# A change to a kernel

A Trainium2 kernel in raw Bass. Each change is traced through the code before it is run; then its result is given, and at the end why.

## The inputs

From the reference program:

~~~python
kernel_name = 'mk_xattn_seq_d2_seqx_r8_e36e69'
~~~

The reference program's inputs, by name, type and shape:

~~~text
x: float32 [64, 128, 128]
ctx_1024: float32 [64, 77, 128]
mask_Bx1xSxS2_fk0: float32 [64, 1, 128, 77]
L0_xattn_Wq: float32 [128, 128]
L0_xattn_bq: float32 [128]
L0_xattn_Wk: float32 [128, 128]
L0_xattn_bk: float32 [128]
L0_xattn_Wv: float32 [128, 128]
L0_xattn_bv: float32 [128]
L0_xattn_Wo: float32 [128, 128]
L0_xattn_bo: float32 [128]
L0_xattn_gamma: float32 [128]
L0_xattn_beta: float32 [128]
L1_xattn_attn_norm_w: float32 [128]
L1_xattn_to_qkv_w: float32 [128, 3072]
L1_xattn_to_out_w: float32 [1024, 128]
L1_xattn_persist_mem: float32 [16, 16, 64]
L1_xattn_mem_pool_norm_w: float32 [128]
L1_xattn_to_mem_tokens_w: float32 [128, 128]
L1_xattn_ff_norm_w: float32 [128]
L1_xattn_ff_w1: float32 [128, 682]
L1_xattn_ff_b1: float32 [682]
L1_xattn_ff_w2: float32 [341, 128]
L1_xattn_ff_b2: float32 [128]
~~~

## The kernel

This version passes the check below. Parts that the changes do not touch are left out, as marked.

~~~python
from contextlib import ExitStack
from functools import partial
import numpy as np
import concourse.bass as bass
from concourse import mybir
ALU = mybir.AluOpType
ACT = mybir.ActivationFunctionType
F32 = mybir.dt.float32
BF16 = mybir.dt.bfloat16
F32R = mybir.dt.float32r
AX_X = mybir.AxisListType.X
B, S, D = 64, 128, 128
S2 = 77
H = 16
HD0 = D // H
GROUP = 4
DH = 64
INNER = H * DH
PAIRS = H // 2
SEG = 64
NSEG = S // SEG
NPM, NM = 16, 16
PRE = 1 + NPM
KEYS = SEG + PRE
VW = DH + 1
DFF = 341
FCH = 3
FROWS = [128, 128, DFF - 256]
LN_EPS, RMS_EPS = 1e-5, 1.1920929e-07
CLAMP = 50.0
BANK = 512
NEG = -1e30
QK = ("q0", "k0", "q1", "k1")
def banks(ctx, nc, psum, stage, first_bank, n_banks, tasks, same_bank=()):
    names = [t[0] for t in tasks]
    steps_on = [n > 0 and name not in same_bank for n, name in enumerate(names)]
    place = [sum(steps_on[:n + 1]) % n_banks for n in range(len(names))]
    fills = [ctx.enter_context(nc.semaphore(f"{stage}_bank{first_bank + n}_filled")) for n in range(n_banks)]
    def in_bank_of(task):
        n = names.index(task)
        users = [m for m in range(len(names)) if place[m] == place[n]]
        return users, users.index(n)
    def at(task):
        return psum[:, first_bank + place[names.index(task)], :]
    def fill(task):
        return fills[place[names.index(task)]]
    def is_filled(task, seq):
        users, position = in_bank_of(task)
        return fill(task), seq * len(users) + (position + 1)
    def is_free(task, seq):
        users, position = in_bank_of(task)
        _, read, k, per_seq = tasks[users[position - 1]]
        if position > 0:
            return read, seq * per_seq + k
        return read, 0 if first(seq) else seq * per_seq + (k - per_seq)
    return at, fill, is_filled, is_free
def steps(semaphore, *names):
    return semaphore, lambda name, seq: seq * len(names) + (names.index(name) + 1)
def wait(eng, signal_count):
    signal, count = signal_count
    if not (isinstance(count, int) and count <= 0):
        eng.wait_ge(signal, count)
def passed(eng, signal):
    eng.sem_inc(signal, 1)
def first(seq):
    return isinstance(seq, int) and seq == 0
def build(nc, x, ctx_in, mask, Wq, bq, Wk, bk, Wv, bv, Wo, bo, gamma, beta, attn_norm_w, to_qkv_w,
          to_out_w, persist_mem, mem_pool_norm_w, to_mem_tokens_w, ff_norm_w, ff_w1, ff_b1, ff_w2, ff_b2,
          c_ident, c_rope, c_headmask, c_causal, c_shift, c_select, c_stack, out):
    with ExitStack() as ctx:
        def sb(name, shape, dt=F32):
            return ctx.enter_context(nc.sbuf_tensor(name, shape, dt))
        def sem(name):
            return ctx.enter_context(nc.semaphore(name))
        psum = ctx.enter_context(nc.psum_tensor("psum", [128, 8, BANK], F32))
        memv_dram = nc.dram_tensor("memv_dram", (B, INNER), F32, kind="Internal").ap()
        wq, wk, wv, wo = (sb(n, [D, D]) for n in ("wq", "wk", "wv", "wo"))
        wqkv = sb("wqkv", [D, 3 * INNER])
        wqkv_hi, wqkv_lo = (sb(n, [D, 3 * INNER], F32R) for n in ("wqkv_hi", "wqkv_lo"))
        wout = sb("wout", [128, PAIRS, D])
        wmem = sb("wmem", [D, D])
        w1 = sb("w1", [D, 2 * DFF])
        w2 = sb("w2", [128, FCH, D])
        cols = sb("cols", [128, 12])
        BQ, BK, BV, NW, PW, FW = range(6)
        ff_bias = sb("ff_bias", [128, 2, FCH])
        half_bg = sb("half_bg", [128, FCH])
        bo_rep, ga_rep, be_rep, b2_rep = (sb(n, [128, D]) for n in ("bo_rep", "ga_rep", "be_rep", "b2_rep"))
        ident = sb("ident", [128, 128])
        ident_b = sb("ident_b", [128, 128], BF16)
        rope = sb("rope", [128, 2, DH])
        headmask, head_bias = (sb(n, [128, 2, GROUP]) for n in ("headmask", "head_bias"))
        causal_b = sb("causal_b", [128, SEG], BF16)
        select_b = sb("select_b", [128, H * NSEG, KEYS], BF16)
        stack_b = sb("stack_b", [128, SEG], BF16)
        shift_b = sb("shift_b", [128, SEG], BF16)
# ... lines 97 to 109 left out
        VB = 4 * HD0 + 40
        v0 = sb("v0", [S2, 4, 4, VB])
# ... lines 112 to 125 left out
        qpad = sb("qpad", [128, PAIRS, NSEG, 2, SEG])
        kall = sb("kall", [128, PAIRS, NSEG, KEYS])
        memk = sb("memk", [128, B, PAIRS])
        vall = [sb(f"vall{s}", [KEYS, H * VW]) for s in range(NSEG)]
        mx = sb("mx", [128, PAIRS * NSEG])
        mt = sb("mt", [128, 2, 2, PAIRS * NSEG], BF16)
# ... lines 132 to 140 left out
        half_gate = sb("half_gate", [128, FCH, S])
        tanh_gate = sb("tanh_gate", [128, FCH, S])
        ug = sb("ug", [128, FCH, S])
        sT = sb("sT", [128, FCH, S])
        x1b = sb("x1b", [S, D])
        out_sb = sb("out_sb", [S, D])
        ctx_all = sb("ctx_all", [S2, B, D])
        stage = sb("stage", [128, H * NSEG * KEYS])
        stage2 = sb("stage2", [128, 3 * SEG])
        ones = sb("ones", [S2, 1])
        nhalf = sb("nhalf", [128, 1])
        pm_sb = sb("pm_sb", [NPM, INNER])
        pool_T = sb("pool_T", [D, B])
        pool_n = sb("pool_n", [B, 3, D])
        pool_st = sb("pool_st", [B, 4])
        pool_nT = sb("pool_nT", [D, B])
        memT = sb("memT", [D, B])
        memv = sb("memv", [B, INNER])
        w_in = sem("w_in")
        ctx_all_in = sem("ctx_all_in")
        pm_v_in = sem("pm_v_in")
        zeros_step = sem("zeros_step")
        zeros_set = sem("zeros_set")
        consts_cast = sem("consts_cast")
        setup_pe, setup_act, setup_dve, setup_pool = sem("setup_pe"), sem("setup_act"), sem("setup_dve"), sem("setup_pool")
        memv_stored = sem("memv_stored")
        dve_passed, pool_passed, sp_passed = sem("dve_passed"), sem("pool_passed"), sem("sp_passed")
# ... lines 168 to 187 left out
        xnT_hi_ready = sem("xnT_hi_ready")
# ... lines 189 to 225 left out
            *[(f"oT{t}", oT_ready, t + 1, 2) for t in range(2)], ("out", x1_ready, 1, 1), ("hnT", hnT_ready, 1, 1), ("gate", gate_ready, 1, 1), ("lin", sT_ready, 1, 1), ("down", out_ready, 1, 1)])
        cross_steps = steps(cross_step, "rden0", "rden1", "bn", "mean", "y")
        self_steps = steps(self_step, "hi", *[f"rden{t}" for t in range(4)])
        weight_loads = [
            (wq[:], Wq), (wk[:], Wk), (wv[:], Wv), (wo[:], Wo), (wqkv[:], to_qkv_w),
            (wout[:], to_out_w.rearrange("(c p) n -> p c n", p=128)), (wmem[:], to_mem_tokens_w), (w1[:], ff_w1),
            (w2[:, 0:2, :], ff_w2[0:256, :].rearrange("(c p) n -> p c n", p=128)), (w2[0:FROWS[2], 2, :], ff_w2[256:DFF, :]),
            (ident[:], c_ident), (rope[:], c_rope), (headmask[:].rearrange("p a b -> p (a b)"), c_headmask),
            (stage2[:, 0:SEG], c_causal), (stage2[:, SEG:2 * SEG], c_stack), (stage2[:, 2 * SEG:3 * SEG], c_shift),
            (stage[:], c_select), (pm_sb[:].rearrange("n (h d) -> n h d", h=H), persist_mem.rearrange("h n d -> n h d")),
        ]
        weight_loads += [(cols[:, n:n + 1], v.rearrange("(p a) -> p a", a=1))
                         for n, v in ((BQ, bq), (BK, bk), (BV, bv), (NW, attn_norm_w), (PW, mem_pool_norm_w), (FW, ff_norm_w))]
        for part in range(2):
            for c in range(FCH):
                lo = part * DFF + 128 * c
                weight_loads.append((ff_bias[0:FROWS[c], part, c:c + 1],
                                     ff_b1[lo:lo + FROWS[c]].rearrange("(p a) -> p a", a=1)))
        weight_loads += [(t[:], v.rearrange("(a n) -> a n", a=1).broadcast_to([128, D]))
                         for t, v in ((bo_rep, bo), (ga_rep, gamma), (be_rep, beta), (b2_rep, ff_b2))]
        WEIGHTS_IN = 16 * len(weight_loads)
        def columns(name):
            lo = INNER * (name[0] == "k") + BANK * int(name[1])
            return slice(lo, lo + BANK)
        block = ctx.enter_context(nc.Block())
        def pipeline(eng, body):
            body(0, None, None)
            body(1, 0, None)
            body(2, 1, 0)
            with eng.Fori(1, B - 2) as i:
                body(i + 2, i + 1, i)
            body(None, B - 1, B - 2)
            body(None, None, B - 1)
        @block.sync
        def _(sp):
            sp.dma_start(ctx_all[:], ctx_in.rearrange("b s d -> s b d")).then_inc(ctx_all_in, 16)
            for dst, src in weight_loads:
                sp.dma_start(dst, src).then_inc(w_in, 16)
            sp.wait_ge(zeros_set, 2)
            for s in range(NSEG):
                sp.dma_start(vall[s][SEG + 1:KEYS, 0:H * VW].rearrange("n (h w) -> n h w", h=H)[:, :, 0:DH],
                             persist_mem.rearrange("h n d -> n h d")).then_inc(pm_v_in, 16)
            sp.wait_ge(setup_act, 7)
            sp.dma_start(memv_dram, memv[:]).then_inc(memv_stored, 16)
            sp.wait_ge(memv_stored, 16)
            def store(f):
                sp.wait_ge(out_ready, f + 1)
                passed(sp, sp_passed)
                sp.dma_start(out[bass.ds(f, 1), :, :].rearrange("b s d -> (b s) d"), out_sb[:]).then_inc(out_stored, 16)
            def body(c, a, f):
                if c is not None:
                    if not first(c):
                        wait(sp, cross_filled("inT", c - 1))
                        passed(sp, sp_passed)
                    wait(sp, (xb_ready, c))
                    passed(sp, sp_passed)
                    sp.dma_start(x_sb[:], x[bass.ds(c, 1), :, :].rearrange("b s d -> (b s) d")).then_inc(inputs_in, 16)
                    sp.dma_start(ctx_sb[:], ctx_in[bass.ds(c, 1), :, :].rearrange("b s d -> (b s) d")).then_inc(inputs_in, 16)
                    sp.dma_start(mask_sb[:], mask[bass.ds(c, 1), :, :, :].rearrange("b u s k -> (b u s) k")).then_inc(inputs_in, 16)
                if a is not None:
                    if not first(a):
                        wait(sp, self_filled("pv3", a - 1))
                        passed(sp, sp_passed)
                    for s in range(NSEG):
                        sp.dma_start(vall[s][SEG:SEG + 1, 0:H * VW].rearrange("n (h w) -> n h w", h=H)[:, :, 0:DH],
                                     memv_dram[bass.ds(a, 1), :].rearrange("b (h d) -> b h d", h=H)).then_inc(memv_in, 16)
                if f is not None and not first(f):
                    store(f - 1)
            pipeline(sp, body)
            store(B - 1)
            sp.wait_ge(out_stored, 16 * B)
        @block.gpsimd
        def _(pool):
            for t in (*vall, qpad, v0, mt, half_gate, tanh_gate):
                nc.gpsimd.memset(t[:], 0.0).then_inc(zeros_step, 1)
            pool.wait_ge(zeros_step, 7)
            nc.gpsimd.memset(ones[:], 1.0)
            nc.gpsimd.memset(nhalf[:], -0.5)
            nc.gpsimd.memset(v0[:, :, :, 4 * HD0:5 * HD0], 1.0)
            for s in range(NSEG):
                nc.gpsimd.memset(vall[s][:, 0:H * VW].rearrange("n (h w) -> n h w", h=H)[:, :, DH:VW], 1.0).then_inc(zeros_step, 1)
            pool.wait_ge(zeros_step, 9)
            for s in range(NSEG):
                mem_col = vall[s][SEG:SEG + 1, 0:H * VW].rearrange("n (h w) -> n h w", h=H)[:, :, DH:VW]
                nc.gpsimd.memset(mem_col, float(NM)).then_inc(zeros_set, 1)
            pool.wait_ge(w_in, WEIGHTS_IN)
            pool.wait_ge(setup_dve, 3)
            nc.gpsimd.tensor_tensor(pool_st[:, 2:3], pool_st[:, 1:2], nhalf[0:B, :], ALU.pow).then_inc(setup_pool, 1)
            pool.wait_ge(setup_act, 7)
            def body(c, a, f):
                def rotated(name):
                    pool.wait_ge(rope_ready, a * 4 + (QK.index(name) + 1))
                    sl = columns(name)
                    nc.gpsimd.tensor_tensor(ra[:, sl], ra[:, sl], rb[:, sl], ALU.add).then_inc(rot_ready, 1)
                def lower(which):
                    rest, lo, width = ((q0T_rest, qmask_lo, S), (k0T_rest, kmask_lo, S2))[which]
                    return nc.gpsimd.tensor_tensor(lo[:], headmask[:, which, :].unsqueeze(2).broadcast_to([D, GROUP, width]),
                                                   rest[:].unsqueeze(1).broadcast_to([D, GROUP, width]), ALU.mult)
                if c is not None:
                    pool.wait_ge(qk0_ready, c + 1)
                    nc.gpsimd.tensor_tensor(q0T_rest[:], q0T[:], q0T_hi[:].bitcast(F32), ALU.subtract)
                    nc.gpsimd.tensor_tensor(k0T_rest[:], k0T[:], k0T_hi[:].bitcast(F32), ALU.subtract).then_inc(rest0_step, 1)
                    pool.wait_ge(rest0_step, c + 1)
                    lower(1)
                if f is not None:
                    pool.wait_ge(ms1_ready, f + 1)
                    nc.gpsimd.tensor_tensor(st1[:, 2:3], st1[:, 0:1], nhalf[:], ALU.pow).then_inc(rms1_ready, 1)
                if c is not None:
                    lower(0).then_inc(lo0_ready, 1)
                if a is not None:
                    for name in QK:
                        rotated(name)
                if a is not None:
                    if not first(a):
                        wait(pool, self_filled("score3", a - 1))
                    mk = memk[:, bass.ds(a, 1), :].rearrange("p b c -> p c b").unsqueeze(2).broadcast_to([128, PAIRS, NSEG, 1])
                    nc.gpsimd.tensor_copy(kall[:, :, :, SEG:SEG + 1], mk).then_inc(memk_ready, 1)
                if f is not None:
                    pool.wait_ge(gate_ready, f + 1)
                    wait(pool, (sT_ready, f))
                    nc.gpsimd.tensor_tensor(ug[:], tanh_gate[:], half_gate[:], ALU.mult).then_inc(tanh_step, 1)
                    pool.wait_ge(tanh_step, f + 1)
                    nc.gpsimd.tensor_tensor(ug[:], ug[:], half_gate[:], ALU.add).then_inc(silu_ready, 1)
                if c is not None:
                    pool.wait_ge(inputs_in, c * 48 + 48)
                    wait(pool, (xn_ready, c))
                    nc.gpsimd.tensor_tensor(xb[:], x_sb[:], bo_rep[:], ALU.add).then_inc(xb_ready, 1)
                if a is not None:
                    pool.wait_ge(xn_ready, a + 1)
                    wait(pool, (x1_ready, a))
                    passed(pool, pool_passed)
                    nc.gpsimd.tensor_scalar(y_keep[:], y[:], 1.0, 0.0, ALU.mult, ALU.add).then_inc(ykeep_ready, 1)
                if f is not None:
                    pool.wait_ge(x1_ready, f + 1)
                    wait(pool, (out_ready, f))
                    nc.gpsimd.tensor_tensor(x1b[:], x1[:], b2_rep[:], ALU.add).then_inc(x1b_ready, 1)
                if c is not None:
                    pool.wait_ge(var0_ready, c + 1)
                    nc.gpsimd.tensor_tensor(st0[:, 3:4], st0[:, 2:3], nhalf[:], ALU.pow).then_inc(rstd0_ready, 1)
                    pool.wait_ge(ms0_ready, c + 1)
                    nc.gpsimd.tensor_tensor(st0[:, 6:7], st0[:, 4:5], nhalf[:], ALU.pow).then_inc(rms0_ready, 1)
            pipeline(pool, body)
        @block.scalar
        def _(act):
            copy = lambda out, in_, **k: nc.scalar.activation(out, in_, ACT.Copy, **k)
            bank = lambda n: psum[:, n, :]
            act.wait_ge(w_in, WEIGHTS_IN)
            for n in range(FCH):
                nc.scalar.mul(half_bg[0:FROWS[n], n:n + 1], ff_bias[0:FROWS[n], 1, n:n + 1], 0.5)
            act.wait_ge(setup_pe, 1)
            copy(pool_T[:], bank(0)[:, 0:B], scale=1.0 / S2).then_inc(setup_act, 1)
            act.wait_ge(setup_pe, 3)
            copy(pool_nT[:], bank(2)[:, 0:B], scale=cols[:, PW:PW + 1]).then_inc(setup_act, 1)
            act.wait_ge(setup_pe, 4)
            copy(memT[:], bank(3)[:, 0:B]).then_inc(setup_act, 1)
            act.wait_ge(setup_pe, 5)
            copy(memk[:].rearrange("p b c -> p c b"), bank(4).rearrange("p (c b) -> p c b", c=PAIRS)).then_inc(setup_act, 1)
            for t in range(2):
                copy(memv[:, BANK * t:BANK * (t + 1)], bank(5 + t)[0:B, :], scale=float(NM)).then_inc(setup_act, 1)
            pk = bank(7)[:, 0:PAIRS * NPM].rearrange("p (c n) -> p c n", c=PAIRS)
            for s in range(NSEG):
                last = copy(kall[:, :, s, SEG + 1:KEYS], pk)
            last.then_inc(setup_act, 1)
            act.wait_ge(zeros_set, 2)
            def body(c, a, f):
                def values(t):
                    wait(act, self_filled(f"v{t}", a))
                    for s in range(NSEG):
                        dst = vall[s][0:SEG, VW * 8 * t:VW * 8 * (t + 1)].rearrange("n (h w) -> n h w", h=8)[:, :, 0:DH]
                        last = copy(dst, self_at(f"v{t}")[SEG * s:SEG * (s + 1), :].rearrange("n (h d) -> n h d", h=8))
                    last.then_inc(v_ready, 1)
                def turned(t):
                    wait(act, self_filled(f"q{t}T", a))
                    for h in range(2):
                        rows = slice(DH * h, DH * (h + 1))
                        last = copy(qpad[rows, 4 * t:4 * t + 4, :, h, :],
                                    self_at(f"q{t}T")[rows, :].rearrange("p (c s i) -> p c s i", c=4, s=NSEG))
                    last.then_inc(q_ready, 1)
                def heads(t):
                    wait(act, ff_filled(f"oT{t}", f))
                    copy(oT[:, 4 * t:4 * t + 4, :].rearrange("p c s -> p (c s)"), ff_at(f"oT{t}")).then_inc(oT_ready, 1)
                def exp_cross(t):
                    act.wait_ge(clip_ready, c * 4 + (t + 1))
                    zt = z0[:, 4 * t:4 * t + 4, :]
                    nc.scalar.activation(zt, zt, ACT.Exp, scale=float(HD0) ** -0.5).then_inc(exp0_ready, 1)
                if c is not None:
                    wait(act, cross_filled("inT", c))
                    wait(act, (z_ready, c * 4))
                    p = cross_at("inT")
                    copy(xT[:], p[:, 0:S])
# ... lines 416 to 435 left out
                if f is not None:
                    wait(act, ff_filled("hnT", f))
                    copy(hnT[:], ff_at("hnT")[:, 0:S], scale=cols[:, FW:FW + 1]).then_inc(hnT_ready, 1)
                if a is not None:
                    values(0)
                if f is not None:
                    wait(act, ff_filled("gate", f))
                    for n in range(FCH):
                        m = FROWS[n]
# ... lines 445 to 454 left out
                if a is not None:
                    turned(1)
                    values(1)
                    for t in range(4):
                        wait(act, self_filled(f"score{t}", a))
                        nc.scalar.activation(probs[:, 2 * t:2 * t + 2, :, :, :].rearrange("k c s h i -> k (c s h i)"),
                                             self_at(f"score{t}")[0:KEYS, :], ACT.Exp, scale=float(DH) ** -0.5).then_inc(probs_ready, 1)
                if c is not None:
                    wait(act, self_filled("xnT", c))
                    copy(xnT_hi[:], self_at("xnT")[:, 0:S], scale=cols[:, NW:NW + 1]).then_inc(xnT_hi_ready, 1)
            pipeline(act, body)
        @block.vector
        def _(dve):
            V = nc.vector
            def then(ins, steps_of, name, seq):
                semaphore, done = steps_of
                ins.then_inc(semaphore, 1)
                wait(dve, (semaphore, done(name, seq)))
            dve.wait_ge(w_in, WEIGHTS_IN)
            for which, bias in ((0, BQ), (1, BK)):
                V.tensor_scalar(head_bias[:, which, :], headmask[:, which, :], cols[:, bias:bias + 1], None, ALU.mult)
            V.tensor_copy(ident_b[:], ident[:])
            V.tensor_copy(causal_b[:], stage2[:, 0:SEG])
            V.tensor_copy(stack_b[:], stage2[:, SEG:2 * SEG])
            V.tensor_copy(shift_b[:], stage2[:, 2 * SEG:3 * SEG])
            V.tensor_copy(select_b[:].rearrange("p n k -> p (n k)"), stage[:])
            V.tensor_copy(wqkv_hi[:], wqkv[:]).then_inc(consts_cast, 1)
            dve.wait_ge(consts_cast, 1)
            V.tensor_tensor(wqkv_lo[:], wqkv[:], wqkv_hi[:].bitcast(F32), ALU.subtract).then_inc(consts_cast, 1)
            dve.wait_ge(setup_pe, 2)
            V.tensor_tensor(bo_rep[:], psum[:, 1, 256:256 + D], bo_rep[:], ALU.add)
            V.tensor_copy(pool_n[:, 0, :], psum[0:B, 1, 0:D]).then_inc(setup_dve, 1)
            dve.wait_ge(setup_dve, 1)
            V.tensor_tensor_reduce(out=pool_n[:, 1, :], in0=pool_n[:, 0, :], in1=pool_n[:, 0, :], scale=1.0, scalar=0.0,
                                   op0=ALU.mult, op1=ALU.add, accum_out=pool_st[:, 0:1]).then_inc(setup_dve, 1)
            dve.wait_ge(setup_dve, 2)
            V.tensor_scalar(pool_st[:, 1:2], pool_st[:, 0:1], 1.0 / D, RMS_EPS, ALU.mult, ALU.add).then_inc(setup_dve, 1)
            dve.wait_ge(setup_pool, 1)
            V.tensor_scalar(pool_n[:, 2, :], pool_n[:, 0, :], pool_st[:, 2:3], None, ALU.mult).then_inc(setup_dve, 1)
            dve.wait_ge(zeros_set, 2)
            def body(c, a, f):
                def rotary(name):
                    wait(dve, self_filled(name, a))
                    sl = columns(name)
                    p = self_at(name).rearrange("n (h d) -> n h d", h=8)
                    V.tensor_tensor(ra[:, sl].rearrange("n (h d) -> n h d", h=8), p,
                                    rope[:, 0, :].unsqueeze(1).broadcast_to([S, 8, DH]), ALU.mult)
                    p = self_at(name).rearrange("n (h e t) -> n h e t", h=8, t=2)[:, :, :, ::-1]
                    V.tensor_tensor(rb[:, sl].rearrange("n (h e t) -> n h e t", h=8, t=2), p,
                                    rope[:, 1, :].rearrange("n (e t) -> n e t", t=2).unsqueeze(1).broadcast_to([S, 8, DH // 2, 2]),
                                    ALU.mult).then_inc(rope_ready, 1)
                def masked(t):
                    wait(dve, cross_filled(f"score{t}", c))
                    V.tensor_tensor(z0[:, 4 * t:4 * t + 4, :], cross_at(f"score{t}")[0:S2, :].rearrange("k (h q) -> k h q", h=4),
                                    wT[:].unsqueeze(1).broadcast_to([S2, 4, S]), ALU.mult).then_inc(z_ready, 1)
                def clamped(t):
                    lim = CLAMP * float(HD0) ** 0.5
                    zt = z0[:, 4 * t:4 * t + 4, :]
                    dve.wait_ge(z_ready, c * 4 + (t + 1))
                    passed(dve, dve_passed)
                    V.tensor_scalar(zt, zt, lim, -lim, ALU.min, ALU.max).then_inc(clip_ready, 1)
                def context_sums(t):
                    wait(dve, cross_filled(f"pv{t}", c))
                    V.reciprocal(rden0[:, t, :], cross_at(f"pv{t}")[:, 0:S]).then_inc(cross_step, 1)
# ... lines 519 to 525 left out
                def normalised(t):
                    wait(dve, self_filled(f"pv{t}", a))
                    p = self_at(f"pv{t}")[:, 0:4 * VW].rearrange("n (h w) -> n h w", h=4)
                    then(V.reciprocal(rden1[:, 4 * t:4 * t + 4].unsqueeze(2), p[:, :, DH:VW]), self_steps, f"rden{t}", a)
                    V.tensor_tensor(o[:, 4 * t:4 * t + 4, :], p[:, :, 0:DH],
                                    rden1[:, 4 * t:4 * t + 4].unsqueeze(2).broadcast_to([S, 4, DH]), ALU.mult).then_inc(o_ready, 1)
# ... lines 532 to 602 left out
                    V.tensor_tensor(r0[:], cross_at("wo")[:, 0:D], xb[:], ALU.add).then_inc(r_ready, 1)
# ... lines 604 to 610 left out
                if c is not None:
# ... lines 612 to 616 left out
                    V.tensor_tensor_reduce(out=ysq[:], in0=y[:], in1=y[:], scale=1.0 / D, scalar=RMS_EPS, op0=ALU.mult, op1=ALU.add,
                                           accum_out=st0[:, 4:5]).then_inc(ms0_ready, 1)
                if f is not None:
                    wait(dve, ff_filled("down", f))
                    dve.wait_ge(x1b_ready, f + 1)
                    wait(dve, (out_stored, f * 16))
                    V.tensor_tensor(out_sb[:], ff_at("down")[:, 0:D], x1b[:], ALU.add).then_inc(out_ready, 1)
                if a is not None:
                    normalised(0)
                if c is not None:
                    if not first(c):
                        wait(dve, self_filled("xnT", c - 1))
                    dve.wait_ge(rms0_ready, c + 1)
                    V.tensor_scalar(xn[:], y[:], st0[:, 6:7], None, ALU.mult).then_inc(xn_ready, 1)
                if a is not None:
                    normalised(1)
                    normalised(2)
                if c is not None:
                    dve.wait_ge(xnT_hi_ready, c + 1)
                    V.scalar_tensor_tensor(out=xnT_lo[:], in0=self_at("xnT")[:, 0:S], scalar=cols[:, NW:NW + 1],
                                           in1=xnT_hi[:].bitcast(F32), op0=ALU.mult, op1=ALU.subtract).then_inc(xnT_lo_ready, 1)
                if a is not None:
                    normalised(3)
            pipeline(dve, body)
        @block.tensor
        def _(pe):
            mm = partial(nc.tensor.matmul, start=True, stop=True, skip_group_check=True)
            bank = lambda n: psum[:, n, :]
            pe.wait_ge(ctx_all_in, 16)
            pe.wait_ge(zeros_set, 2)
            for b in range(B):
                last = mm(bank(0)[:, b:b + 1], ctx_all[:, b, :], ones[:])
            last.then_inc(setup_pe, 1)
            pe.wait_ge(w_in, WEIGHTS_IN)
            pe.wait_ge(setup_act, 1)
            mm(bank(1)[:, 256:256 + D], cols[:, BV:BV + 1].broadcast_to([D, S]), wo[:])
            nc.tensor.transpose(bank(1)[0:B, 0:D], pool_T[:], ident[:]).then_inc(setup_pe, 1)
            pe.wait_ge(setup_dve, 4)
            nc.tensor.transpose(bank(2)[:, 0:B], pool_n[:, 2, :], ident[0:B, 0:B]).then_inc(setup_pe, 1)
            pe.wait_ge(setup_act, 2)
            mm(bank(3)[:, 0:B], wmem[:], pool_nT[:]).then_inc(setup_pe, 1)
            pe.wait_ge(setup_act, 3)
            for n in range(PAIRS):
                mm(bank(4)[:, B * n:B * (n + 1)], wqkv[:, INNER + 128 * n:INNER + 128 * (n + 1)], memT[:])
            for t in range(2):
                mm(bank(5 + t)[0:B, :], memT[:], wqkv[:, 2 * INNER + BANK * t:2 * INNER + BANK * (t + 1)])
            for n in range(PAIRS):
                last = nc.tensor.transpose(bank(7)[:, NPM * n:NPM * (n + 1)], pm_sb[:, 128 * n:128 * (n + 1)], ident[0:NPM, 0:NPM])
            last.then_inc(setup_pe, 1)
            pe.wait_ge(setup_act, 7)
            pe.wait_ge(consts_cast, 2)
            pe.wait_ge(pm_v_in, 16 * NSEG)
            q_upper = qpad[:].bitcast(BF16).rearrange("p c s h (i t) -> p c s h i t", t=2)[:, :, :, :, :, 1]
            k_upper = kall[:].bitcast(BF16).rearrange("p c s (k t) -> p c s k t", t=2)[:, :, :, :, 1]
            v0_flat = v0[:].rearrange("k g r w -> k (g r w)")
            def body(c, a, f):
                def project(name):
                    lo = INNER * "qkv".index(name[0]) + BANK * int(name[1])
                    wait(pe, self_free(name, a))
                    w = slice(lo, lo + BANK)
                    mm(self_at(name), xnT_hi[:], wqkv_hi[:, w], stop=False)
                    mm(self_at(name), xnT_hi[:], wqkv_lo[:, w], start=False, stop=False)
                    mm(self_at(name), xnT_lo[:], wqkv_hi[:, w], start=False).then_inc(self_fill(name), 1)
                def cross_scores(t):
                    wait(pe, cross_free(f"score{t}", c))
# ... lines 682 to 684 left out
                    mm(out, kmask_hi[:, t, :], q_lo, start=False, stop=False)
                    mm(out, kmask_lo[:, t, :], q_hi, start=False).then_inc(cross_fill(f"score{t}"), 1)
                def weigh_cross(t):
                    wait(pe, cross_free(f"pv{t}", c))
# ... lines 689 to 703 left out
                def scores(t):
                    wait(pe, self_free(f"score{t}", a))
                    for n in range(4):
                        pair, s = 2 * t + n // 2, n % 2
                        mm(self_at(f"score{t}")[0:KEYS, 128 * n:128 * (n + 1)], kall[:, pair, s, :],
                           qpad[:, pair, s, :, :].rearrange("p h i -> p (h i)"), start=n == 0, stop=False)
# ... lines 710 to 716 left out
                def weigh(t):
                    for n in range(4):
                        pair, h = 2 * t + n // 2, n % 2
                        for s in range(NSEG):
                            w = VW * (4 * t + n)
                            last = mm(self_at(f"pv{t}")[SEG * s:SEG * (s + 1), VW * n:VW * (n + 1)],
                                      probs[:, pair, s, h, :], vall[s][:, w:w + VW])
                    last.then_inc(self_fill(f"pv{t}"), 1)
# ... lines 725 to 819 left out
                if c is not None:
                    pe.wait_ge(c0T_ready, c * 2 + 2)
                    mm(cross_at("wo")[:, 0:D], c0T[:], wo[:]).then_inc(cross_fill("wo"), 1)
                if a is not None:
                    scores(3)
# ... lines 825 to 840 left out
                if c is not None:
                    wait(pe, self_free("xnT", c))
                    pe.wait_ge(xn_ready, c + 1)
                    nc.tensor.transpose(self_at("xnT")[:, 0:S], xn[:], ident[:]).then_inc(self_fill("xnT"), 1)
                if a is not None:
                    pe.wait_ge(probs_ready, a * 4 + 4)
                    weigh(3)
            pipeline(pe, body)
    return nc
def constants():
    f = np.float32
    inv = (f(1.0) / f(10000.0) ** (np.arange(0, DH, 2, dtype=f) / f(DH))).astype(f)
    ang = (np.arange(S, dtype=f)[:, None] * inv[None, :]).astype(f).astype(np.float64)
    cos, sin = np.cos(ang), np.sin(ang)
    rope = np.stack([np.repeat(cos, 2, 1), np.stack([-sin, sin], -1).reshape(S, DH)], 1).astype(f)
    head = np.arange(D)[:, None] // HD0
    headmask = np.concatenate([head % GROUP == np.arange(GROUP), head // GROUP == np.arange(GROUP)], 1).astype(f)
    i = np.arange(SEG)
    causal = np.tile(np.where(i[None, :] > i[:, None], NEG, 0.0), (2, 1)).astype(f)
    stack = np.tile(np.eye(SEG), (2, 1)).astype(f)
    shift = np.concatenate([np.zeros((64, SEG)), np.where(i[:, None] > i[None, :], NEG, 0.0)]).astype(f)
    select = np.zeros((128, H, NSEG, KEYS), f)
    for s in range(NSEG):
        for part in range(2):
            for h in range(H):
                select[h % 2 * 32 + part * 16 + h // 2 * NSEG + s, h, s, :] = 1.0
    for j in range(SEG):
        select[64 + j, :, :, j] = 1.0
    return {"c_ident": np.eye(128, dtype=f), "c_rope": rope, "c_headmask": headmask, "c_causal": causal,
            "c_shift": shift, "c_select": select.reshape(128, -1), "c_stack": stack}
INPUTS = ["x", "ctx_1024", "mask_Bx1xSxS2_fk0"] + [f"L0_xattn_{n}" for n in ("Wq", "bq", "Wk", "bk", "Wv", "bv", "Wo", "bo", "gamma", "beta")] + [
    f"L1_xattn_{n}" for n in ("attn_norm_w", "to_qkv_w", "to_out_w", "persist_mem", "mem_pool_norm_w", "to_mem_tokens_w",
                              "ff_norm_w", "ff_w1", "ff_b1", "ff_w2", "ff_b2")]
def kernel(**inputs):
# ... lines 875 to 878 left out
    for name, value in [(n, inputs[n]) for n in INPUTS] + list(constants().items()):
        value = np.ascontiguousarray(value)
        arrays[f"in_{name}"] = value
        args.append(nc.dram_tensor(f"in_{name}", value.shape, mybir.dt.from_np(value.dtype), kind="ExternalInput").ap())
    out = nc.dram_tensor("out", (B, S, D), F32, kind="ExternalOutput").ap()
# ... lines 884 to 886 left out
~~~

## The check

Each version is built for the chip and then run in the instruction-level simulator with its race detector on. The run must end, and the outputs must be finite and agree with the reference within bounds. A version can fail by a data race, a semaphore race, a deadlock, NaN or inf, wrong values, a read of memory that it has not written, or a refusal by the build. The simulator fills memory that was never written with NaN and refuses most reads of bytes that still belong to an earlier tile. The race detector takes semaphore waits and drains, with what follows from them, as order. Queue order serves between TensorE's matmuls and transposes, except in the row-tile case below; on another engine it does not order a compute instruction's write after an earlier compute instruction's read, whatever the distance. It also counts as data races, when nothing orders them, two engines on one PSUM bank and 32-partition quadrant, reads included; two matmuls from different row tiles of one tiling mode into one bank and quadrant; and two Pool instructions in which different Q7 cores both read or both write the same 16 partitions, the cores being counted from each operand's start partition. A wait on an engine's compute instruction covers its earlier compute instructions. Most reads of SBUF or PSUM bytes last written under another tensor's name are refused, padding included.

## Change 1, to the kernel above

~~~diff
--- before.py
+++ after.py
@@ -30,6 +30,7 @@
 CLAMP = 50.0
 BANK = 512
 NEG = -1e30
+CHUNKS = 4
 QK = ("q0", "k0", "q1", "k1")
 def banks(ctx, nc, psum, stage, first_bank, n_banks, tasks, same_bank=()):
     names = [t[0] for t in tasks]
@@ -144,23 +145,26 @@
         sT = sb("sT", [128, FCH, S])
         x1b = sb("x1b", [S, D])
         out_sb = sb("out_sb", [S, D])
-        ctx_all = sb("ctx_all", [S2, B, D])
+        HALF = (S2 + 1) // 2
+        ctx_all = sb("ctx_all", [2 * B, HALF, D])
+        ctx_sums = sb("ctx_sums", [2 * B, CHUNKS + 1, D])
         stage = sb("stage", [128, H * NSEG * KEYS])
         stage2 = sb("stage2", [128, 3 * SEG])
-        ones = sb("ones", [S2, 1])
         nhalf = sb("nhalf", [128, 1])
         pm_sb = sb("pm_sb", [NPM, INNER])
-        pool_T = sb("pool_T", [D, B])
         pool_n = sb("pool_n", [B, 3, D])
         pool_st = sb("pool_st", [B, 4])
         pool_nT = sb("pool_nT", [D, B])
         memT = sb("memT", [D, B])
         memv = sb("memv", [B, INNER])
+        cross_w_in = sem("cross_w_in")
         w_in = sem("w_in")
-        ctx_all_in = sem("ctx_all_in")
+        ctx_all_in = [sem(f"ctx_all{k}_in") for k in range(CHUNKS)]
+        ctx_sums_step = sem("ctx_sums_step")
         pm_v_in = sem("pm_v_in")
         zeros_step = sem("zeros_step")
         zeros_set = sem("zeros_set")
+        wqkv_hi_ready = sem("wqkv_hi_ready")
         consts_cast = sem("consts_cast")
         setup_pe, setup_act, setup_dve, setup_pool = sem("setup_pe"), sem("setup_act"), sem("setup_dve"), sem("setup_pool")
         memv_stored = sem("memv_stored")
@@ -226,30 +230,33 @@
             *[(f"oT{t}", oT_ready, t + 1, 2) for t in range(2)], ("out", x1_ready, 1, 1), ("hnT", hnT_ready, 1, 1), ("gate", gate_ready, 1, 1), ("lin", sT_ready, 1, 1), ("down", out_ready, 1, 1)])
         cross_steps = steps(cross_step, "rden0", "rden1", "bn", "mean", "y")
         self_steps = steps(self_step, "hi", *[f"rden{t}" for t in range(4)])
+        columns_loads = lambda *pairs: [(cols[:, n:n + 1], v.rearrange("(p a) -> p a", a=1)) for n, v in pairs]
+        row_loads = lambda *pairs: [(t[:], v.rearrange("(a n) -> a n", a=1).broadcast_to([128, D])) for t, v in pairs]
+        cross_loads = [(ident[:], c_ident), (wq[:], Wq), (wk[:], Wk), (wv[:], Wv),
+                       *columns_loads((BQ, bq), (BK, bk), (BV, bv)), (headmask[:].rearrange("p a b -> p (a b)"), c_headmask),
+                       (wo[:], Wo), *row_loads((bo_rep, bo), (ga_rep, gamma), (be_rep, beta))]
         weight_loads = [
-            (wq[:], Wq), (wk[:], Wk), (wv[:], Wv), (wo[:], Wo), (wqkv[:], to_qkv_w),
-            (wout[:], to_out_w.rearrange("(c p) n -> p c n", p=128)), (wmem[:], to_mem_tokens_w), (w1[:], ff_w1),
+            (wqkv[:], to_qkv_w), *columns_loads((NW, attn_norm_w), (PW, mem_pool_norm_w), (FW, ff_norm_w)), (wmem[:], to_mem_tokens_w),
+            (stage2[:, 0:SEG], c_causal), (stage2[:, SEG:2 * SEG], c_stack), (stage2[:, 2 * SEG:3 * SEG], c_shift),
+            (pm_sb[:].rearrange("n (h d) -> n h d", h=H), persist_mem.rearrange("h n d -> n h d")),
+            (rope[:], c_rope), (stage[:], c_select), (wout[:], to_out_w.rearrange("(c p) n -> p c n", p=128)), (w1[:], ff_w1),
             (w2[:, 0:2, :], ff_w2[0:256, :].rearrange("(c p) n -> p c n", p=128)), (w2[0:FROWS[2], 2, :], ff_w2[256:DFF, :]),
-            (ident[:], c_ident), (rope[:], c_rope), (headmask[:].rearrange("p a b -> p (a b)"), c_headmask),
-            (stage2[:, 0:SEG], c_causal), (stage2[:, SEG:2 * SEG], c_stack), (stage2[:, 2 * SEG:3 * SEG], c_shift),
-            (stage[:], c_select), (pm_sb[:].rearrange("n (h d) -> n h d", h=H), persist_mem.rearrange("h n d -> n h d")),
+            *row_loads((b2_rep, ff_b2)),
         ]
-        weight_loads += [(cols[:, n:n + 1], v.rearrange("(p a) -> p a", a=1))
-                         for n, v in ((BQ, bq), (BK, bk), (BV, bv), (NW, attn_norm_w), (PW, mem_pool_norm_w), (FW, ff_norm_w))]
         for part in range(2):
             for c in range(FCH):
                 lo = part * DFF + 128 * c
                 weight_loads.append((ff_bias[0:FROWS[c], part, c:c + 1],
                                      ff_b1[lo:lo + FROWS[c]].rearrange("(p a) -> p a", a=1)))
-        weight_loads += [(t[:], v.rearrange("(a n) -> a n", a=1).broadcast_to([128, D]))
-                         for t, v in ((bo_rep, bo), (ga_rep, gamma), (be_rep, beta), (b2_rep, ff_b2))]
-        WEIGHTS_IN = 16 * len(weight_loads)
+        CROSS_WEIGHTS_IN, WEIGHTS_IN = 16 * len(cross_loads), 16 * len(weight_loads)
+        chunk = [slice(HALF * k // CHUNKS, HALF * (k + 1) // CHUNKS) for k in range(CHUNKS)]
         def columns(name):
             lo = INNER * (name[0] == "k") + BANK * int(name[1])
             return slice(lo, lo + BANK)
         block = ctx.enter_context(nc.Block())
-        def pipeline(eng, body):
+        def pipeline(eng, body, rest_of_setup):
             body(0, None, None)
+            rest_of_setup()
             body(1, 0, None)
             body(2, 1, 0)
             with eng.Fori(1, B - 2) as i:
@@ -258,16 +265,21 @@
             body(None, None, B - 1)
         @block.sync
         def _(sp):
-            sp.dma_start(ctx_all[:], ctx_in.rearrange("b s d -> s b d")).then_inc(ctx_all_in, 16)
-            for dst, src in weight_loads:
-                sp.dma_start(dst, src).then_inc(w_in, 16)
-            sp.wait_ge(zeros_set, 2)
-            for s in range(NSEG):
-                sp.dma_start(vall[s][SEG + 1:KEYS, 0:H * VW].rearrange("n (h w) -> n h w", h=H)[:, :, 0:DH],
-                             persist_mem.rearrange("h n d -> n h d")).then_inc(pm_v_in, 16)
-            sp.wait_ge(setup_act, 7)
-            sp.dma_start(memv_dram, memv[:]).then_inc(memv_stored, 16)
-            sp.wait_ge(memv_stored, 16)
+            for dst, src in cross_loads:
+                sp.dma_start(dst, src).then_inc(cross_w_in, 16)
+            def rest_of_setup():
+                for k, tokens in enumerate(chunk):
+                    for half in range(2):
+                        n = min(tokens.stop, S2 - HALF * half) - tokens.start
+                        lo = HALF * half + tokens.start
+                        sp.dma_start(ctx_all[B * half:B * (half + 1), tokens.start:tokens.start + n, :],
+                                     ctx_in[:, lo:lo + n, :]).then_inc(ctx_all_in[k], 16)
+                for dst, src in weight_loads:
+                    sp.dma_start(dst, src).then_inc(w_in, 16)
+                sp.wait_ge(zeros_set, 3)
+                for s in range(NSEG):
+                    sp.dma_start(vall[s][SEG + 1:KEYS, 0:H * VW].rearrange("n (h w) -> n h w", h=H)[:, :, 0:DH],
+                                 persist_mem.rearrange("h n d -> n h d")).then_inc(pm_v_in, 16)
             def store(f):
                 sp.wait_ge(out_ready, f + 1)
                 passed(sp, sp_passed)
@@ -283,7 +295,11 @@
                     sp.dma_start(ctx_sb[:], ctx_in[bass.ds(c, 1), :, :].rearrange("b s d -> (b s) d")).then_inc(inputs_in, 16)
                     sp.dma_start(mask_sb[:], mask[bass.ds(c, 1), :, :, :].rearrange("b u s k -> (b u s) k")).then_inc(inputs_in, 16)
                 if a is not None:
-                    if not first(a):
+                    if first(a):
+                        sp.wait_ge(setup_act, 6)
+                        sp.dma_start(memv_dram, memv[:]).then_inc(memv_stored, 16)
+                        sp.wait_ge(memv_stored, 16)
+                    else:
                         wait(sp, self_filled("pv3", a - 1))
                         passed(sp, sp_passed)
                     for s in range(NSEG):
@@ -291,27 +307,28 @@
                                      memv_dram[bass.ds(a, 1), :].rearrange("b (h d) -> b h d", h=H)).then_inc(memv_in, 16)
                 if f is not None and not first(f):
                     store(f - 1)
-            pipeline(sp, body)
+            pipeline(sp, body, rest_of_setup)
             store(B - 1)
             sp.wait_ge(out_stored, 16 * B)
         @block.gpsimd
         def _(pool):
-            for t in (*vall, qpad, v0, mt, half_gate, tanh_gate):
+            nc.gpsimd.memset(nhalf[:], -0.5)
+            for t in (v0, *vall, qpad, mt, half_gate, tanh_gate):
                 nc.gpsimd.memset(t[:], 0.0).then_inc(zeros_step, 1)
             pool.wait_ge(zeros_step, 7)
-            nc.gpsimd.memset(ones[:], 1.0)
-            nc.gpsimd.memset(nhalf[:], -0.5)
-            nc.gpsimd.memset(v0[:, :, :, 4 * HD0:5 * HD0], 1.0)
+            nc.gpsimd.memset(v0[:, :, :, 4 * HD0:5 * HD0], 1.0).then_inc(zeros_set, 1)
             for s in range(NSEG):
                 nc.gpsimd.memset(vall[s][:, 0:H * VW].rearrange("n (h w) -> n h w", h=H)[:, :, DH:VW], 1.0).then_inc(zeros_step, 1)
             pool.wait_ge(zeros_step, 9)
             for s in range(NSEG):
                 mem_col = vall[s][SEG:SEG + 1, 0:H * VW].rearrange("n (h w) -> n h w", h=H)[:, :, DH:VW]
                 nc.gpsimd.memset(mem_col, float(NM)).then_inc(zeros_set, 1)
-            pool.wait_ge(w_in, WEIGHTS_IN)
-            pool.wait_ge(setup_dve, 3)
-            nc.gpsimd.tensor_tensor(pool_st[:, 2:3], pool_st[:, 1:2], nhalf[0:B, :], ALU.pow).then_inc(setup_pool, 1)
-            pool.wait_ge(setup_act, 7)
+            pool.wait_ge(setup_dve, 1)
+            def rest_of_setup():
+                pool.wait_ge(setup_dve, 4)
+                nc.gpsimd.tensor_tensor(pool_st[:, 1:2], pool_st[:, 0:1], nhalf[0:B, :], ALU.pow).then_inc(setup_pool, 1)
+                pool.wait_ge(w_in, WEIGHTS_IN)
+                pool.wait_ge(setup_act, 6)
             def body(c, a, f):
                 def rotated(name):
                     pool.wait_ge(rope_ready, a * 4 + (QK.index(name) + 1))
@@ -364,29 +381,31 @@
                     nc.gpsimd.tensor_tensor(st0[:, 3:4], st0[:, 2:3], nhalf[:], ALU.pow).then_inc(rstd0_ready, 1)
                     pool.wait_ge(ms0_ready, c + 1)
                     nc.gpsimd.tensor_tensor(st0[:, 6:7], st0[:, 4:5], nhalf[:], ALU.pow).then_inc(rms0_ready, 1)
-            pipeline(pool, body)
+            pipeline(pool, body, rest_of_setup)
         @block.scalar
         def _(act):
             copy = lambda out, in_, **k: nc.scalar.activation(out, in_, ACT.Copy, **k)
             bank = lambda n: psum[:, n, :]
-            act.wait_ge(w_in, WEIGHTS_IN)
-            for n in range(FCH):
-                nc.scalar.mul(half_bg[0:FROWS[n], n:n + 1], ff_bias[0:FROWS[n], 1, n:n + 1], 0.5)
-            act.wait_ge(setup_pe, 1)
-            copy(pool_T[:], bank(0)[:, 0:B], scale=1.0 / S2).then_inc(setup_act, 1)
-            act.wait_ge(setup_pe, 3)
-            copy(pool_nT[:], bank(2)[:, 0:B], scale=cols[:, PW:PW + 1]).then_inc(setup_act, 1)
-            act.wait_ge(setup_pe, 4)
-            copy(memT[:], bank(3)[:, 0:B]).then_inc(setup_act, 1)
-            act.wait_ge(setup_pe, 5)
-            copy(memk[:].rearrange("p b c -> p c b"), bank(4).rearrange("p (c b) -> p c b", c=PAIRS)).then_inc(setup_act, 1)
-            for t in range(2):
-                copy(memv[:, BANK * t:BANK * (t + 1)], bank(5 + t)[0:B, :], scale=float(NM)).then_inc(setup_act, 1)
-            pk = bank(7)[:, 0:PAIRS * NPM].rearrange("p (c n) -> p c n", c=PAIRS)
-            for s in range(NSEG):
-                last = copy(kall[:, :, s, SEG + 1:KEYS], pk)
-            last.then_inc(setup_act, 1)
-            act.wait_ge(zeros_set, 2)
+            act.wait_ge(cross_w_in, CROSS_WEIGHTS_IN)
+            act.wait_ge(setup_dve, 1)
+            act.wait_ge(zeros_set, 3)
+            def rest_of_setup():
+                act.wait_ge(w_in, WEIGHTS_IN)
+                copy(wqkv_hi[:], wqkv[:]).then_inc(wqkv_hi_ready, 1)
+                for n in range(FCH):
+                    nc.scalar.mul(half_bg[0:FROWS[n], n:n + 1], ff_bias[0:FROWS[n], 1, n:n + 1], 0.5)
+                act.wait_ge(setup_pe, 3)
+                copy(pool_nT[:], bank(4)[:, 0:B], scale=cols[:, PW:PW + 1]).then_inc(setup_act, 1)
+                act.wait_ge(setup_pe, 4)
+                copy(memT[:], bank(5)[:, 0:B]).then_inc(setup_act, 1)
+                act.wait_ge(setup_pe, 5)
+                copy(memk[:].rearrange("p b c -> p c b"), bank(6).rearrange("p (c b) -> p c b", c=PAIRS)).then_inc(setup_act, 1)
+                for t in range(2):
+                    copy(memv[:, BANK * t:BANK * (t + 1)], bank((7, 2)[t])[0:B, :], scale=float(NM)).then_inc(setup_act, 1)
+                pk = bank(3)[:, 0:PAIRS * NPM].rearrange("p (c n) -> p c n", c=PAIRS)
+                for s in range(NSEG):
+                    last = copy(kall[:, :, s, SEG + 1:KEYS], pk)
+                last.then_inc(setup_act, 1)
             def body(c, a, f):
                 def values(t):
                     wait(act, self_filled(f"v{t}", a))
@@ -462,7 +481,7 @@
                 if c is not None:
                     wait(act, self_filled("xnT", c))
                     copy(xnT_hi[:], self_at("xnT")[:, 0:S], scale=cols[:, NW:NW + 1]).then_inc(xnT_hi_ready, 1)
-            pipeline(act, body)
+            pipeline(act, body, rest_of_setup)
         @block.vector
         def _(dve):
             V = nc.vector
@@ -470,28 +489,35 @@
                 semaphore, done = steps_of
                 ins.then_inc(semaphore, 1)
                 wait(dve, (semaphore, done(name, seq)))
-            dve.wait_ge(w_in, WEIGHTS_IN)
+            dve.wait_ge(cross_w_in, CROSS_WEIGHTS_IN)
             for which, bias in ((0, BQ), (1, BK)):
                 V.tensor_scalar(head_bias[:, which, :], headmask[:, which, :], cols[:, bias:bias + 1], None, ALU.mult)
-            V.tensor_copy(ident_b[:], ident[:])
-            V.tensor_copy(causal_b[:], stage2[:, 0:SEG])
-            V.tensor_copy(stack_b[:], stage2[:, SEG:2 * SEG])
-            V.tensor_copy(shift_b[:], stage2[:, 2 * SEG:3 * SEG])
-            V.tensor_copy(select_b[:].rearrange("p n k -> p (n k)"), stage[:])
-            V.tensor_copy(wqkv_hi[:], wqkv[:]).then_inc(consts_cast, 1)
-            dve.wait_ge(consts_cast, 1)
-            V.tensor_tensor(wqkv_lo[:], wqkv[:], wqkv_hi[:].bitcast(F32), ALU.subtract).then_inc(consts_cast, 1)
-            dve.wait_ge(setup_pe, 2)
-            V.tensor_tensor(bo_rep[:], psum[:, 1, 256:256 + D], bo_rep[:], ALU.add)
-            V.tensor_copy(pool_n[:, 0, :], psum[0:B, 1, 0:D]).then_inc(setup_dve, 1)
-            dve.wait_ge(setup_dve, 1)
-            V.tensor_tensor_reduce(out=pool_n[:, 1, :], in0=pool_n[:, 0, :], in1=pool_n[:, 0, :], scale=1.0, scalar=0.0,
-                                   op0=ALU.mult, op1=ALU.add, accum_out=pool_st[:, 0:1]).then_inc(setup_dve, 1)
-            dve.wait_ge(setup_dve, 2)
-            V.tensor_scalar(pool_st[:, 1:2], pool_st[:, 0:1], 1.0 / D, RMS_EPS, ALU.mult, ALU.add).then_inc(setup_dve, 1)
-            dve.wait_ge(setup_pool, 1)
-            V.tensor_scalar(pool_n[:, 2, :], pool_n[:, 0, :], pool_st[:, 2:3], None, ALU.mult).then_inc(setup_dve, 1)
-            dve.wait_ge(zeros_set, 2)
+            dve.wait_ge(setup_pe, 1)
+            V.tensor_tensor(bo_rep[:], psum[:, 2, 256:256 + D], bo_rep[:], ALU.add).then_inc(setup_dve, 1)
+            dve.wait_ge(zeros_set, 3)
+            V.memset(ctx_all[B:2 * B, S2 - HALF:HALF, :], 0.0).then_inc(ctx_sums_step, 1)
+            dve.wait_ge(ctx_sums_step, 1)
+            for k, tokens in enumerate(chunk):
+                dve.wait_ge(ctx_all_in[k], 32)
+                V.reduce_sum(ctx_sums[:, k, :], ctx_all[:, tokens, :].rearrange("p s d -> p d s"), AX_X).then_inc(ctx_sums_step, 1)
+            dve.wait_ge(ctx_sums_step, CHUNKS + 1)
+            V.reduce_sum(ctx_sums[:, CHUNKS, :], ctx_sums[:, 0:CHUNKS, :].rearrange("p s d -> p d s"), AX_X).then_inc(setup_dve, 1)
+            def rest_of_setup():
+                dve.wait_ge(setup_pe, 2)
+                V.tensor_scalar(pool_n[:, 0, :], psum[0:B, 3, 0:D], 1.0 / S2, None, ALU.mult).then_inc(setup_dve, 1)
+                dve.wait_ge(setup_dve, 3)
+                V.tensor_tensor_reduce(out=pool_n[:, 1, :], in0=pool_n[:, 0, :], in1=pool_n[:, 0, :], scale=1.0 / D, scalar=RMS_EPS,
+                                       op0=ALU.mult, op1=ALU.add, accum_out=pool_st[:, 0:1]).then_inc(setup_dve, 1)
+                dve.wait_ge(setup_pool, 1)
+                V.tensor_scalar(pool_n[:, 2, :], pool_n[:, 0, :], pool_st[:, 1:2], None, ALU.mult).then_inc(setup_dve, 1)
+                dve.wait_ge(w_in, WEIGHTS_IN)
+                dve.wait_ge(wqkv_hi_ready, 1)
+                V.tensor_tensor(wqkv_lo[:], wqkv[:], wqkv_hi[:].bitcast(F32), ALU.subtract)
+                V.tensor_copy(ident_b[:], ident[:])
+                V.tensor_copy(causal_b[:], stage2[:, 0:SEG])
+                V.tensor_copy(stack_b[:], stage2[:, SEG:2 * SEG])
+                V.tensor_copy(shift_b[:], stage2[:, 2 * SEG:3 * SEG])
+                V.tensor_copy(select_b[:].rearrange("p n k -> p (n k)"), stage[:]).then_inc(consts_cast, 1)
             def body(c, a, f):
                 def rotary(name):
                     wait(dve, self_filled(name, a))
@@ -637,35 +663,32 @@
                                            in1=xnT_hi[:].bitcast(F32), op0=ALU.mult, op1=ALU.subtract).then_inc(xnT_lo_ready, 1)
                 if a is not None:
                     normalised(3)
-            pipeline(dve, body)
+            pipeline(dve, body, rest_of_setup)
         @block.tensor
         def _(pe):
             mm = partial(nc.tensor.matmul, start=True, stop=True, skip_group_check=True)
             bank = lambda n: psum[:, n, :]
-            pe.wait_ge(ctx_all_in, 16)
-            pe.wait_ge(zeros_set, 2)
-            for b in range(B):
-                last = mm(bank(0)[:, b:b + 1], ctx_all[:, b, :], ones[:])
-            last.then_inc(setup_pe, 1)
-            pe.wait_ge(w_in, WEIGHTS_IN)
-            pe.wait_ge(setup_act, 1)
-            mm(bank(1)[:, 256:256 + D], cols[:, BV:BV + 1].broadcast_to([D, S]), wo[:])
-            nc.tensor.transpose(bank(1)[0:B, 0:D], pool_T[:], ident[:]).then_inc(setup_pe, 1)
-            pe.wait_ge(setup_dve, 4)
-            nc.tensor.transpose(bank(2)[:, 0:B], pool_n[:, 2, :], ident[0:B, 0:B]).then_inc(setup_pe, 1)
-            pe.wait_ge(setup_act, 2)
-            mm(bank(3)[:, 0:B], wmem[:], pool_nT[:]).then_inc(setup_pe, 1)
-            pe.wait_ge(setup_act, 3)
-            for n in range(PAIRS):
-                mm(bank(4)[:, B * n:B * (n + 1)], wqkv[:, INNER + 128 * n:INNER + 128 * (n + 1)], memT[:])
-            for t in range(2):
-                mm(bank(5 + t)[0:B, :], memT[:], wqkv[:, 2 * INNER + BANK * t:2 * INNER + BANK * (t + 1)])
-            for n in range(PAIRS):
-                last = nc.tensor.transpose(bank(7)[:, NPM * n:NPM * (n + 1)], pm_sb[:, 128 * n:128 * (n + 1)], ident[0:NPM, 0:NPM])
-            last.then_inc(setup_pe, 1)
-            pe.wait_ge(setup_act, 7)
-            pe.wait_ge(consts_cast, 2)
-            pe.wait_ge(pm_v_in, 16 * NSEG)
+            pe.wait_ge(cross_w_in, CROSS_WEIGHTS_IN)
+            mm(bank(2)[:, 256:256 + D], cols[:, BV:BV + 1].broadcast_to([D, S]), wo[:]).then_inc(setup_pe, 1)
+            def rest_of_setup():
+                pe.wait_ge(w_in, WEIGHTS_IN)
+                pe.wait_ge(setup_dve, 2)
+                mm(bank(3)[0:B, 0:D], stage2[:, SEG:2 * SEG], ctx_sums[:, CHUNKS, :]).then_inc(setup_pe, 1)
+                pe.wait_ge(setup_dve, 5)
+                nc.tensor.transpose(bank(4)[:, 0:B], pool_n[:, 2, :], ident[0:B, 0:B]).then_inc(setup_pe, 1)
+                pe.wait_ge(setup_act, 1)
+                mm(bank(5)[:, 0:B], wmem[:], pool_nT[:]).then_inc(setup_pe, 1)
+                pe.wait_ge(setup_act, 2)
+                for n in range(PAIRS):
+                    mm(bank(6)[:, B * n:B * (n + 1)], wqkv[:, INNER + 128 * n:INNER + 128 * (n + 1)], memT[:])
+                for t in range(2):
+                    mm(bank((7, 2)[t])[0:B, :], memT[:], wqkv[:, 2 * INNER + BANK * t:2 * INNER + BANK * (t + 1)])
+                for n in range(PAIRS):
+                    last = nc.tensor.transpose(bank(3)[:, NPM * n:NPM * (n + 1)], pm_sb[:, 128 * n:128 * (n + 1)], ident[0:NPM, 0:NPM])
+                last.then_inc(setup_pe, 1)
+                pe.wait_ge(setup_act, 6)
+                pe.wait_ge(consts_cast, 1)
+                pe.wait_ge(pm_v_in, 16 * NSEG)
             q_upper = qpad[:].bitcast(BF16).rearrange("p c s h (i t) -> p c s h i t", t=2)[:, :, :, :, :, 1]
             k_upper = kall[:].bitcast(BF16).rearrange("p c s (k t) -> p c s k t", t=2)[:, :, :, :, 1]
             v0_flat = v0[:].rearrange("k g r w -> k (g r w)")
@@ -845,7 +868,7 @@
                 if a is not None:
                     pe.wait_ge(probs_ready, a * 4 + 4)
                     weigh(3)
-            pipeline(pe, body)
+            pipeline(pe, body, rest_of_setup)
     return nc
 def constants():
     f = np.float32
~~~

### Trace

1. The hunks, in order.
- `CHUNKS = 4` is added.
- `ctx_all` becomes `[128, 39, 128]`. `ctx_sums [128, 5, 128]` is new. `ones` and `pool_T` go. New semaphores are `cross_w_in`, four `ctx_all_in`, `ctx_sums_step` and `wqkv_hi_ready`.
- The loads split into `cross_loads` (`cross_w_in`) and `weight_loads` (`w_in`). `pipeline` calls `rest_of_setup()` between `body(0, None, None)` and `body(1, 0, None)`.
- SP: context chunks, the weights and `pm_v_in` move after body(0). The `memv_dram` store moves into `first(a)`.
- Pool: memsets are reordered, `zeros_set` now reaches 3, and the pow moves to `pool_st[:, 1:2]`.
- ACT: the setup copies are deferred, on banks 4, 5, 6, 7, 2, 3. `wqkv_hi` moves here.
- DVE: `bo_rep` comes first, then memset and reductions of `ctx_all`. The rest is deferred.
- PE: the bias matmul goes to bank 2 and the pooling matmul to bank 3. The rest is deferred.

2. Space. `ctx_all` goes from 64·128·4 = 32768 bytes to 39·128·4 = 19968 per partition. `ctx_sums` adds 2560. `ones` and `pool_T` disappear, so the total shrinks.

3. Context chunks. `HALF` = 39 and the slices are 0:9, 9:19, 19:29, 29:39. For k=3, half 1: n = min(39, 38) − 29 = 9 and lo = 68, so tokens 68..76 land in columns 29:38 of partitions 64..127. Column 38 there is the hole. `V.memset(ctx_all[B:2 * B, S2 - HALF:HALF, :], 0.0)` covers 38:39 exactly, disjoint from the DMA. Each chunk semaphore receives 2·16 = 32 and DVE waits for 32, the full count. Every byte is written before the reduction.

4. `ctx_sums_step`: the memset gives 1 and the four reductions bring it to 5. `dve.wait_ge(ctx_sums_step, CHUNKS + 1)` is 5. The last reduction reads slots 0..3 and writes slot 4, so there is no overlap.

5. Could start-up deadlock, since DVE waits for context chunks before body(0) while SP issues them after its own body(0)? SP body(0) has `first(c)` true, `wait(sp, (xb_ready, c))` has count 0 and is skipped, and a and f are None. SP therefore reaches `rest_of_setup` unblocked. Its `zeros_set` wait needs only the Pool memsets, which precede `pool.wait_ge(setup_dve, 1)`. DVE needs `setup_pe` 1, which PE gives after `cross_w_in`. No cycle.

6. Counts. `zeros_step`: seven memsets, then 9 after the two column memsets. `zeros_set`: v0 ones plus two, which is 3, and the waits ask 3. `nhalf` precedes increments that Pool waits for. `setup_dve`: bo_rep 1, sums 2, pool_n row 0 3, square sum 4, row 2 5. Waits of 1, 2, 3, 4, 5 match. `setup_act`: pool_nT 1, memT 2, memk 3, memv 4 and 5, kall 6. `setup_pe` runs 1..5 with matching waits. `consts_cast` is 1.

7. Pool arithmetic. `c_stack` is two stacked 64×64 identities, so `stage2[:, SEG:2 * SEG]` as lhsT against `ctx_sums[:, CHUNKS, :]` adds partitions b and 64+b. Scaling by 1/77 gives the mean. The `tensor_tensor_reduce` with `scale=1.0 / D, scalar=RMS_EPS` takes the form used for `ms0_ready`, giving mean square plus eps. The pow of that by −0.5 is the reciprocal root. Values hold.

8. PSUM. Bank 3 is written by the pooling matmul after `setup_dve` 2, which DVE gives before body(0). Does some body(0) reader of bank 3 remain? PE first passes the xnT transpose, which needs `xn_ready` 1, so only the xnT readers can still be active. The bank of xnT depends on lines left out, so this stays open. Bank 4 waits for `setup_dve` 5, which follows DVE's `xnT_lo` read, and that read follows ACT's through `xnT_hi_ready`. Bank 3 is rewritten after `setup_act` 2, past DVE's read.

9. Which operands does body(0) read before anyone waits for `w_in`? `ident`, `wq`, `wk`, `wv`, `wo`, `headmask`, columns BQ, BK, BV, `bo_rep`, `ga_rep` and `be_rep` are in `cross_loads`. Pool's use of `bo_rep` and `headmask` is covered by `setup_dve` 1, which follows the DVE wait on `cross_w_in`.

10. The end of the c part also runs in body(0). ACT has, under `if c is not None`, `copy(xnT_hi[:], self_at("xnT")[:, 0:S], scale=cols[:, NW:NW + 1])`. DVE has `V.scalar_tensor_tensor(out=xnT_lo[:], ..., scalar=cols[:, NW:NW + 1], ...)`. Who writes `cols[:, NW]`? `*columns_loads((NW, attn_norm_w), ...)` sits in `weight_loads`, counted by `w_in`, and SP issues it in `rest_of_setup`.

11. Is that load ordered before these reads by another route? ACT waits before body(0) for `cross_w_in`, `setup_dve` 1 and `zeros_set` 3. Its xnT wait leads to PE's transpose, which follows `xn_ready` and DVE's work. DVE waits for `cross_w_in`, `setup_pe` 1, `zeros_set` 3 and the `ctx_all_in` chunks. Pool waits for `setup_dve` 1. Every printed wait on `w_in` is in a `rest_of_setup`, after body(0). The chunk semaphores belong to earlier DMAs, and "DMA: Bandwidth & Descriptors" in the Trainium skill says that only the full completion count shows a DMA's data landed. The DMA write of `cols[:, NW]` and the ACT and DVE reads in body(0) are thus unordered. Before the change `act.wait_ge(w_in, WEIGHTS_IN)` and its DVE twin stood in front of everything.

12. Would it be seen as unwritten memory instead? SP issues the NW load after about 2.5 MB of context and 1.5 MB of `wqkv`, while DVE starts body(0) only after the context landed and must then run the whole cross stage. The column has probably landed by then, so the value is likely right, yet the order is missing. A refused read of an unwritten column is the less likely form.

13. Remaining readers: `cols[:, FW]`, `rope`, `b2_rep`, `wout`, `w1`, `w2` belong to a or f parts and come after `w_in`. `wqkv_lo` waits for `wqkv_hi_ready`. PE waits for `consts_cast` and `pm_v_in`. The `memv_dram` store waits for `setup_act` 6 and completes before the reload. These close.

14. Weighing. The unordered pair on `cols[:, NW:NW + 1]` exists on every schedule, and between a DMA's write and a read by ACT or DVE the race detector takes only waits and drains, with what follows from them, as order. The bank 3 question is merely possible. The left-out parts of body would have to order the `NW` load before these reads to save it, which nothing printed suggests. The forecast is a data race between the NW weight load and the xnT scaling of sequence 0.

Verdict before the run: it fails with a data race (chance of passing: 7 in 100).

### Result

The version failed with a data race.

~~~text
RaceCondition: Single-core race (core 0)
READ(cols) without proper synchronization with prior op WRITE(cols) that updates w_in to 32, but this READ only waited on w_in >= 0. The prior op is SDMA packets on HWDGE queue of SP (qSPDynamicHW) engines 0,1,2,3,4,5,6,7,8,9,10,11,12,13,14,15 (#24 on engine 0).
Prior Instruction I-77 :  SP DMACopy out=[dt.float32@cols_set+3:[[12, 128], [1, 1]]] in=[dt.float32@in_L1_xattn_attn_norm_w_set:[[1, 128], [1, 1]]] queue=qSPDynamicHW mode=Copy oob_is_err=True cce_op=AluOpType.bypass single_packet=False ant_dge_precooked=True  update:S[w_in]+=16
Current Instruction I-423 : ACT Activation wait:S[self_bank2_filled]>=1 out=[dt.float32r@xnT_hi_set:[[128, 128], [1, 128]]] in=[dt.float32@psum_set+1024:[[4096, 128], [1, 128]], 0, dt.float32@cols_set+3:[[12, 128], [1, 1]], 0] func=ActivationFunctionType.Copy  update:S[xnT_hi_ready]++1
~~~

## Trying a fix

Steps 10 and 11 found this fault. I-77 is the `NW` load, second in `weight_loads`, hence `w_in` to 32; `cols_set+3` is column `NW`. I-423 writes `xnT_hi` in body(0). The load has to be counted by `cross_w_in`, on which ACT and DVE already wait.

~~~diff
--- before.py
+++ after.py
@@ -234,8 +234,8 @@
         row_loads = lambda *pairs: [(t[:], v.rearrange("(a n) -> a n", a=1).broadcast_to([128, D])) for t, v in pairs]
         cross_loads = [(ident[:], c_ident), (wq[:], Wq), (wk[:], Wk), (wv[:], Wv),
-                       *columns_loads((BQ, bq), (BK, bk), (BV, bv)), (headmask[:].rearrange("p a b -> p (a b)"), c_headmask),
+                       *columns_loads((BQ, bq), (BK, bk), (BV, bv), (NW, attn_norm_w)), (headmask[:].rearrange("p a b -> p (a b)"), c_headmask),
                        (wo[:], Wo), *row_loads((bo_rep, bo), (ga_rep, gamma), (be_rep, beta))]
         weight_loads = [
-            (wqkv[:], to_qkv_w), *columns_loads((NW, attn_norm_w), (PW, mem_pool_norm_w), (FW, ff_norm_w)), (wmem[:], to_mem_tokens_w),
+            (wqkv[:], to_qkv_w), *columns_loads((PW, mem_pool_norm_w), (FW, ff_norm_w)), (wmem[:], to_mem_tokens_w),
             (stage2[:, 0:SEG], c_causal), (stage2[:, SEG:2 * SEG], c_stack), (stage2[:, 2 * SEG:3 * SEG], c_shift),
             (pm_sb[:].rearrange("n (h d) -> n h d", h=H), persist_mem.rearrange("h n d -> n h d")),
~~~

ACT and DVE wait for the full `CROSS_WEIGHTS_IN` before body(0), so both `NW` reads follow the load. Both totals come from list lengths and adjust themselves; space and the SP order of `rest_of_setup` stay. The message puts xnT at element 1024, bank 2, so step 8's bank 3 doubt about its readers goes. PE rewrites bank 2 after `setup_act` 2. What remains is a second fault in left-out lines of the early body(0). Chance of passing: 87 in 100.

The patched version passed the check.

The pass confirms that counting the `NW` load on `cross_w_in` orders it before both reads; the patched version was not run on a chip. It cures the fault and adds no wait: the waits on `cross_w_in` that already stand before body(0) now cover one more load. What it gives up is the deferral of this one column load; `PW` and `FW` stay deferred. The forecast's worry about a second fault in left-out lines did not come true under the check.

## Why change 1 failed

The deciding rule comes from the check text: between a DMA's write and a read by ACT or DVE, only waits and drains, with what follows from them, give order. The Trainium skill's DMA page agrees: data has landed only at that DMA's full completion count. In the original kernel the `w_in` wait stood first on ACT and DVE and protected both `NW` reads.

On a chip nothing holds ACT back until the column lands, so a stale scale is possible. The head start makes it unlikely; not run.

The trace in hindsight. The trace's forecast was right, and steps 10 and 11 decided it. Step 8 rested on left-out lines for the bank of xnT. The message closes that doubt: `psum_set+1024`, at 512 values per bank, puts xnT in bank 2. Bank 2 is rewritten in setup only after `setup_act` 2, which follows DVE's xnT read. The patched version keeps the bank assignment and passes, so the check finds no second fault there. Step 12 guessed at timing; the result shows a race report rather than a refused read of an unwritten column, which agrees but does not measure arrival on a chip.

To carry over. When loads are split over two semaphores and the first pipeline stage moves ahead of the second wait, list every operand that stage reads to its very end, per-partition scale columns included, and check that each one's load is ordered before the read, for example by a wait already passed for the full count of that load's semaphore or by a chain of waits that leads back to such a wait.
